# A change to a kernel

A Trainium2 kernel in raw Bass. Each change is traced through the code before it is run; then its result is given, and at the end why.

## The inputs

From the reference program:

~~~python
kernel_name = 'mk_metaformer_d4_conv_nchw256_r2_1d916c'
~~~

The reference program's inputs, by name, type and shape:

~~~text
x: float32 [8, 128, 32, 32]
L0_conv_w_off: float32 [27, 128, 3, 3]
L0_conv_b_off: float32 [27]
L0_conv_w_conv: float32 [128, 1152]
L0_ffn_gate_w: float32 [128, 8]
L0_ffn_gate_b: float32 [8]
L0_ffn_W1: float32 [8, 128, 256]
L0_ffn_b1: float32 [8, 256]
L0_ffn_W2: float32 [8, 256, 128]
L0_ffn_b2: float32 [8, 128]
L1_conv_weight: float32 [128, 128, 3, 3]
L1_conv_bias: float32 [128]
L1_ffn_W_gat: float32 [128, 16]
L1_ffn_att_src: float32 [4, 4]
L1_ffn_att_dst: float32 [4, 4]
L1_ffn_b_gat: float32 [16]
L1_ffn_ln_gamma: float32 [16]
L1_ffn_ln_beta: float32 [16]
L1_ffn_W1: float32 [4, 128, 256]
L1_ffn_b1: float32 [4, 256]
L1_ffn_W2: float32 [4, 256, 128]
L1_ffn_b2: float32 [4, 128]
L1_ffn_edge_index: int32 [2, 524288]
L2_conv_W_in: float32 [128, 512]
L2_conv_conv_w: float32 [256, 1, 4]
L2_conv_conv_b: float32 [256]
L2_conv_W_x: float32 [256, 40]
L2_conv_W_dt: float32 [8, 256]
L2_conv_b_dt: float32 [256]
L2_conv_A_log: float32 [256, 16]
L2_conv_D: float32 [256]
L2_conv_W_out: float32 [256, 128]
L2_ffn_router_w: float32 [8, 128]
L2_ffn_w1: float32 [8, 128, 128]
L2_ffn_b1: float32 [8, 128]
L2_ffn_w2: float32 [8, 128, 128]
L2_ffn_b2: float32 [8, 128]
L3_conv_W: float32 [128, 128, 3, 3]
L3_ffn_gate_w: float32 [128, 8]
L3_ffn_gate_b: float32 [8]
L3_ffn_w1: float32 [8, 128, 512]
L3_ffn_b1: float32 [8, 512]
L3_ffn_w2: float32 [8, 512, 128]
L3_ffn_b2: float32 [8, 128]
~~~

## The kernel

This version passes the check below. Parts that the changes do not touch are left out, as marked.

~~~python
from contextlib import ExitStack
import numpy as np
import concourse.bass as bass
from concourse import mybir
FP32 = mybir.dt.float32
I32 = mybir.dt.int32
U32 = mybir.dt.uint32
BF16 = mybir.dt.bfloat16
ALU = mybir.AluOpType
ACT = mybir.ActivationFunctionType
AX = mybir.AxisListType
P = 128
IMAGES, SIDE = 8, 32
POS = SIDE * SIDE
TOKENS = IMAGES * POS
BLK = 512
BLOCKS = TOKENS // BLK
TILES = TOKENS // P
PADDED = SIDE + 2
TAPS = 9
HUGE = 1.0e30
class Link:
    def __init__(self, eng, sem, base=0, apart=False):
        self.eng, self.sem, self.base, self.n, self.apart = eng, sem, base, 0, apart
    def __call__(self, ins):
        self.n += 1
        ins.then_inc(self.sem, 1)
        self.eng.wait_ge(self.sem, self.base + self.n)
        if self.apart:
            self.eng.nop(nofuse=True)
class Core:
    def __init__(self, nc, a, ctx):
        self.nc, self.a, self.ctx, self.sems = nc, a, ctx, []
# ... lines 34 to 41 stand in the diff
    def sem(self, name):
        self.sems.append(self.nc.alloc_semaphore(name=name))
        return self.sems[-1]
    def release(self):
        self.nc.clear_and_free_semaphores(self.sems)
        self.nc.all_engine_barrier()
        self.sems = []
    def image(self, b):
        return self.pad[:, :].rearrange("p (b y x) -> p b y x", b=IMAGES, y=PADDED)[:, b, :, :]
def start(K):
    nc, a = K.nc, K.a
    x_in, const = K.sem("x_in"), K.sem("constants_in")
    with nc.Block() as block:
        @block.sync
        def _(sp):
            for b in range(IMAGES):
                sp.dma_start(K.x[:, b * POS:(b + 1) * POS], a["x"][b].rearrange("c y x -> c (y x)")).then_inc(x_in, 16)
            sp.dma_start(K.ident[:, :], a["identity"]).then_inc(const, 16)
            sp.wait_ge(x_in, 16 * IMAGES)
            sp.wait_ge(const, 16)
# ... lines 62 to 68 stand in the diff
    with nc.Block() as block:
        @block.sync
        def _(sp):
            for b in range(IMAGES):
                sp.dma_start(a["out"][b].rearrange("c y x -> c (y x)"), K.x[:, b * POS:(b + 1) * POS]).then_inc(stored, 16)
            sp.wait_ge(stored, 16 * IMAGES)
# ... lines 75 to 148 stand in the diff
        rhs = K.image(i)[:, 16 * h + ky:16 * h + ky + 16, kx:kx + SIDE]
        last = pe.matmul(out, weights[:, t, :], rhs, start=(t == 0), stop=(t == TAPS - 1))
    return last
def conv_residual(K, tag, weight, bias=None):
    nc = K.nc
    loaded, w_ready, conv_done, added = K.sem(tag + "_w_loaded"), K.sem(tag + "_w_ready"), K.sem(tag + "_conv_done"), K.sem(tag + "_added")
    chain = K.sem(tag + "_chain")
    extreme, reduced = K.sem(tag + "_extreme"), K.sem(tag + "_reduced")
    with ExitStack() as ctx:
# ... lines 158 to 160 left out
        acc = K.bank[0:2]
        with nc.Block() as block:
            @block.sync
            def _(sp):
                sp.dma_start(w[:, :, :], weight).then_inc(loaded, 16)
                if bias is not None:
                    sp.dma_start(bt[:, :], bias).then_inc(loaded, 16)
            @block.gpsimd
            def _(pool):
                if bias is not None:
                    pool.wait_ge(extreme, 1)
                    pool.partition_all_reduce(s[:, 2:4], s[:, 0:2], P, bass.bass_isa.ReduceOp.max).then_inc(reduced, 1)
            @block.tensor
            def _(pe):
                pe.wait_ge(w_ready, 1)
                with pe.Fori(0, IMAGES) as i:
                    for h in range(2):
                        pe.wait_ge(added, i * 2 + h + 1)
                        conv_taps(pe, K, i, h, acc[h][:, :], w).then_inc(conv_done, 1)
            @block.vector
            def _(dve):
# ... lines 182 to 185 left out
                else:
                    link = Link(dve, chain)
                    flat = w[:, :, :].rearrange("p t o -> p (t o)")
# ... lines 189 to 203 left out
                    dve.tensor_scalar(flat, flat, s[:, 5:6], s[:, 4:5], ALU.subtract, ALU.mult).then_inc(w_ready, 1)
                dve.sem_inc(added, 2)
                with dve.Fori(0, IMAGES) as i:
                    for h in range(2):
                        dve.wait_ge(conv_done, i * 2 + h + 1)
                        blk = K.x[:, bass.ds(i * POS + h * BLK, BLK)]
                        dve.scalar_tensor_tensor(blk, acc[h][:, :], bt[:, 0:1], blk, ALU.add, ALU.add).then_inc(added, 1)
DY_ROWS, DX_ROWS, MASK_ROWS, OFF_ROWS = 0, TAPS, 2 * TAPS, 3 * TAPS
CHUNKS = POS // P
ANCHORS = SIDE + 1
CORNERS = 4
def deformable(K, tag):
    nc, a = K.nc, K.a
    sem = lambda name: K.sem(f"{tag}_{name}")
    SLOTS = 4
# ... lines 219 to 234 stand in the diff
        neg_qy, neg_qx, b_off = sb("neg_qy", [P, CHUNKS]), sb("neg_qx", [P, 1]), sb("b_off", [P, OFF_ROWS])
        base, zero = sb("base", [P, CHUNKS, OFF_ROWS]), sb("zero", [ANCHORS, P])
        img, flat = sb("img", [P, POS]), sb("flat", [OFF_ROWS, POS])
        tok = sb("tok", [P, CHUNKS, P])
        rows = [sb(f"rows{r}", [P, TAPS, CORNERS, P]) for r in range(SLOTS)]
        sums = [sb(f"sums{j}", [P, TAPS, P]) for j in range(2)]
        zt = [sb(f"zt{j}", [P, TAPS, GROUP * P]) for j in range(2)]
        off = sb("off", [P, CHUNKS, OFF_ROWS])
        mask = sb("mask", [P, CHUNKS, TAPS])
        clip, near, over, dist = [sb(n, [P, CHUNKS, 2 * TAPS]) for n in ("clip", "near", "over", "dist")]
        whole = sb("whole", [P, CHUNKS, 2 * TAPS], I32)
# ... lines 246 to 267 stand in the diff
                        sp.dma_start(grid[1 - dy:1 - dy + SIDE, dx * SIDE, c, :], zero[0:SIDE, :]).then_inc(table_in[b % 2], 16)
# ... lines 269 to 277 stand in the diff
                for n in range(N):
                    b, k, r = n // CHUNKS, n % CHUNKS, n % SLOTS
                    if k == 0:
# ... lines 281 to 287 stand in the diff
                                                in_offset=bass.IndirectOffsetOnAxis(ap=idx[b % 2][:, k * TAPS + t:k * TAPS + t + 1], axis=0)).then_inc(rows_in[r], 16)
            @block.tensor
            def _(pe):
# ... lines 291 to 313 stand in the diff
                        pe.wait_ge(tok_out, b * HALF + q)
                    for j in range(2):
                        at = (2 * q + j) * P
# ... lines 317 to 342 stand in the diff
            @block.scalar
            def _(act):
                act.preload_act_table_set("sigmoid_and_others")
                def tokens(b, q):
# ... lines 347 to 353 stand in the diff
                        act.wait_ge(table_in[(b - 1) % 2], ((b - 1) // 2 + 1) * IMAGE_STORES)
                    act.copy(tok[:, 2 * q:2 * q + 2, :].rearrange("p k c -> p (k c)"), tok_bank[:, 0:2 * P]).then_inc(tok_out, 1)
                def masks(b):
                    act.wait_ge(off_taken, b + 1)
# ... lines 358 to 373 stand in the diff
                    if k < HALF and b + 1 < IMAGES:
                        tokens(b + 1, k)
                    if k == HALF + 1 and b + 1 < IMAGES:
                        masks(b + 1)
# ... lines 378 to 390 stand in the diff
                def take_image(b):
                    if b:
# ... lines 393 to 399 stand in the diff
                link(dve.tensor_tensor(base[:, :, :], base[:, :, :], b_off[:, :].unsqueeze(1).broadcast_to([P, CHUNKS, OFF_ROWS]), ALU.add))
                def places(b):
# ... lines 402 to 408 stand in the diff
                    dve.wait_ge(off_taken, b + 1)
                    link(dve.tensor_scalar(clip[:, :, :], at, -2.0, float(SIDE + 1), ALU.max, ALU.min))
                    link(dve.tensor_copy(whole[:, :, :], clip[:, :, :]))
                    link(dve.tensor_copy(near[:, :, :], whole[:, :, :]))
                    link(dve.tensor_tensor(over[:, :, :], near[:, :, :], clip[:, :, :], ALU.is_gt))
# ... lines 414 to 416 left out
                    if b >= 2:
                        dve.wait_ge(rows_in[SLOTS - 1], (b - 1) * (CHUNKS // SLOTS) * GATHERS)
# ... lines 419 to 422 left out
                    link(dve.tensor_scalar(over[:, :, :], dist[:, :, :], -1.0, None, ALU.add))
                    dve.tensor_scalar(hat0[:, :, :], hat0[:, :, :], -1.0, 0.0, ALU.add, ALU.min)
                    link(dve.scalar_tensor_tensor(hat1[:, :, :], over[:, :, :], -1.0, over[:, :, :], ALU.mult, ALU.max))
                    link(dve.tensor_scalar(hat1[:, :, :], hat1[:, :, :], -1.0, 0.0, ALU.add, ALU.min))
                    dve.wait_ge(masked, b + 1)
# ... lines 428 to 437 stand in the diff
                    blk = K.x[:, h * GROUP * P:(h + 1) * GROUP * P]
                    dve.tensor_tensor(blk, blk, out_bank, ALU.add).then_inc(added, 1)
                places(0)
                take_image(1)
                for n in range(N):
                    b, k, r = n // CHUNKS, n % CHUNKS, n % SLOTS
# ... lines 444 to 456 stand in the diff
                            take_image(b + 2)
                    if n % GROUP == 1 and n > GROUP:
                        residual(n // GROUP - 1)
                residual(N // GROUP - 1)
# ... lines 461 to 467 left out
def moe(K, tag, E, F, kind, names):
# ... lines 469 to 473 left out
    loaded = s("loaded")
    R = 3 * E
    with ExitStack() as ctx:
        sb = lambda n, shape, dt=FP32: ctx.enter_context(nc.sbuf_tensor(f"{tag}_{n}", shape, dt))
# ... lines 478 to 483 left out
        with ExitStack() as inner:
# ... lines 485 to 493 left out
            logits, shifted, exped, chain = s("logits"), s("shifted"), s("exped"), s("chain")
            gated, turned, copied, idx_in = s("gated"), s("turned"), s("copied"), s("idx_in")
# ... lines 496 to 528 left out
                def _(act):
                    act.wait_ge(shifted, 1)
                    act.activation(p[:, :, :], tmp[:, :, :], ACT.Exp).then_inc(exped, 1)
                    n = 0
                    for _, dst in turns:
                        for g in range(BLOCKS):
                            act.wait_ge(turned, n + 1)
                            act.copy(dst[:, g * BLK:(g + 1) * BLK], K.bank[1 + n % 2][0:R, :]).then_inc(copied, 1)
                            n += 1
# ... lines 538 to 610 left out
        gate_spread, hid_ready, act_done, hid_gated, y_ready, added, ychain = (
# ... lines 612 to 615 left out
            def _(sp):
                sp.dma_start(w2[:, :, :], w2d.rearrange("e (c f) d -> f (e c) d", f=P)).then_inc(w2_in, 16)
# ... lines 618 to 641 left out
            def _(act):
                if kind != "first":
                    act.preload_act_table_set("gelu_and_others")
                act.wait_ge(wload, 16 * 5)
                with act.Fori(0, IMAGES) as i:
                    for h in range(2):
                        n = i * 2 + h
                        for k in range(STEPS):
                            act.wait_ge(hid_ready, n * STEPS + k + 1)
                            act.activation(hid[k % 3][:, :], h_bank[k % 3][:, :], ACT.Relu if kind == "first" else ACT.Gelu, bias=b1[:, k:k + 1]).then_inc(act_done, 1)
# ... lines 652 to 684 left out
D_INNER, D_STATE, D_CONV, DT_RANK = 256, 16, 4, 8
# ... lines 686 to 697 left out
def state_space(K, tag):
    nc, a = K.nc, K.a
    sem = lambda name: K.sem(f"{tag}_{name}")
# ... lines 701 to 705 left out
    loaded, const_ready, diag_ready, chain = sem("loaded"), sem("const_ready"), sem("diag_ready"), sem("chain_act")
    xm_made, conv_made, rows_made, dt_made, gate_made, out_made = [
        sem(n) for n in ("xm_made", "conv_made", "rows_made", "dt_made", "gate_made", "out_made")]
    xm_ready, raw_ready, xs_ready, rows_ready, logged, dt_ready = [
        sem(n) for n in ("xm_ready", "raw_ready", "xs_ready", "rows_ready", "logged", "dt_ready")]
# ... lines 711 to 713 left out
        sem(n) for n in ("rows_stored", "dtx_ready", "fed", "decay_ready", "scanned", "carried")]
    c_spread, weighted_dve, weighted_pool, summed_dve, summed_pool, y_out = [
        sem(n) for n in ("c_spread", "weighted_dve", "weighted_pool", "summed_dve", "summed_pool", "y_out")]
# ... lines 717 to 726 left out
    with ExitStack() as ctx:
        sb = lambda n, shape, dt=FP32: ctx.enter_context(nc.sbuf_tensor(f"{tag}_{n}", shape, dt))
# ... lines 729 to 745 left out
        y_bank, c_bank, bank = K.bank[4:6], K.bank[6], K.bank[7]
        both = lambda t: t[:, :].unsqueeze(1).broadcast_to([P, HALVES, BLK])
        piece = lambda c: slice(c * BLK, (c + 1) * BLK)
        grid = lambda t: t.rearrange("p (y x) -> p y x", x=SIDE)
        with nc.Block() as block:
            @block.sync
            def _(sp):
# ... lines 753 to 760 left out
                def image(i):
                    for d in range(DIRECTIONS):
                        g, j = i * DIRECTIONS + d, d % 2
                        sp.wait_ge(rows_stored, (g + 1) * 16)
                        for k in range(UNITS):
# ... lines 766 to 769 left out
                            if m >= 0 and m % D_STATE in POOL_STATES:
                                n = by_pool(0, m)
                                sp.wait_ge(weighted_pool, by_pool(g, m) + 1)
                                row = D_STATE + m % D_STATE
# ... lines 774 to 782 left out
            def _(pool):
# ... lines 784 to 803 left out
                def image(i, first=False):
# ... lines 805 to 843 left out
            def _(pe):
# ... lines 845 to 885 left out
                def image(i, first=False):
# ... lines 887 to 1148 left out
LANE = 128
CHUNK = P * LANE
EC = EDGES // CHUNK
# ... lines 1152 to 1154 left out
ROW = HEADS * (1 + EXPERTS1)
STATE = HEADS * (2 + EXPERTS1)
NODE_BITS, EDGE_BITS, LANE_BITS = 13, 19, 7
# ... lines 1158 to 1173 left out
    low = 1 << bit
# ... lines 1175 to 1183 left out
        last = dve.tensor_tensor(b[:, :, d, :, 1, :], x, z, ALU.min if d else ALU.max)
# ... lines 1185 to 1187 left out
    sem = lambda name: K.sem(f"{tag}_{name}")
    loaded, steps, turned, moved = sem("edges_loaded"), sem("steps"), sem("turned"), sem("moved")
# ... lines 1190 to 1198 left out
            def _(sp):
                for j in range(2):
                    sp.dma_start(raw[j][:, :], a["L1_ffn_edge_index"][j].rearrange("(p f) -> p f", p=P)).then_inc(loaded, 16)
                sp.dma_start(sign[:, :], a["sort_sign"]).then_inc(loaded, 16)
                sp.wait_ge(zeros_made, 1)
                for table in tables:
                    n, width = EDGES // P // ZERO_ROWS, ZERO_ROWS * table.shape[1]
                    sp.dma_start(table.rearrange("(p n e) f -> p n (e f)", p=P, n=n), zeros[:, 0:width].unsqueeze(1).broadcast_to([P, n, width])).then_inc(cleared, 16)
                sp.wait_ge(cleared, 16 * len(tables))
            @block.gpsimd
            def _(pool):
                pool.memset(zeros, 0.0).then_inc(zeros_made, 1)
# ... lines 1211 to 1241 left out
            def _(act):
                cur, turns = 0, 0
                for what, layout, bit, direction, k in plan:
                    if what == "turn":
                        for q in (2, 3):
                            act.wait_ge(turned, 4 * turns + q + 1)
                            move(act, True, layout, k, q, keys[1 - cur]).then_inc(moved, 1)
                        turns += 1
                    cur = 1 - cur
# ... lines 1251 to 1283 left out
def graph_attention(K, tag):
    nc, a = K.nc, K.a
    sem = lambda name: K.sem(f"{tag}_{name}")
# ... lines 1287 to 1290 left out
    with ExitStack() as ctx:
        sb = lambda n, shape, dt=FP32: ctx.enter_context(nc.sbuf_tensor(f"{tag}_{n}", shape, dt))
# ... lines 1293 to 1296 left out
        with ExitStack() as outer:
# ... lines 1298 to 1301 left out
            with ExitStack() as inner:
                keys = [inner.enter_context(nc.sbuf_tensor(f"{tag}_keys{j}", [P, COLS], FP32)) for j in range(2)]
# ... lines 1304 to 1311 left out
        sb = lambda n, shape, dt=FP32: ctx.enter_context(K.nc.sbuf_tensor(f"{tag}_{n}", shape, dt))
        self.src_idx, self.dstf, self.node_rows, self.dst_rows = src_idx, dstf, node_rows, dst_rows
        self.idx = [sb(f"idx{j}", [P, LANE + 1], I32) for j in range(2)]
        self.rows = [sb(f"rows{j}", [P, LANE, HEADS, 1 + EXPERTS1]) for j in range(2)]
# ... lines 1316 to 1327 left out
def busy_chunks(eng, chunks, known=None):
# ... lines 1329 to 1331 left out
def count_edges(K, tag, keys, lo, src_idx, dstf, count, first, end, chunks, sources):
    nc, a = K.nc, K.a
    sem = lambda name: K.sem(f"{tag}_{name}")
    chain, loaded, hot_ready, hot_used, bank_free, added, summed = sem("chain"), sem("loaded"), sem("hot_ready"), sem("hot_used"), sem("bank_free"), sem("added"), sem("summed")
    all_ones, counted_real, chunks_known = sem("all_ones"), sem("counted_real"), sem("chunks_known")
    G = 16
# ... lines 1338 to 1340 left out
        sb = lambda n, shape, dt=FP32: ctx.enter_context(nc.sbuf_tensor(f"{tag}_{n}", shape, dt))
        hi = keys
        iota, below = sb("iota", [P, P]), sb("below", [P, P])
        ones, zero = sb("ones", [P, P]), sb("zero", [P, TILES])
# ... lines 1345 to 1349 left out
            def _(sp):
                sp.dma_start(iota[:, :], a["column_number"]).then_inc(loaded, 16)
                sp.dma_start(below[:, :], a["strictly_below"]).then_inc(loaded, 16)
            @block.gpsimd
            def _(pool):
                for j in range(2):
                    pool.wait_ge(sources.idx_ready, j + 1)
                    pool.nop(nofuse=True)
                    sources.gather(pool, j)
# ... lines 1359 to 1429 left out
def node_tables(K, tag, h, asrc, adst, node_rows, dst_rows):
    nc, a = K.nc, K.a
    sem = lambda name: K.sem(f"{tag}_{name}")
    loaded, made, chain, stored = sem("loaded"), sem("made"), sem("chain"), sem("stored")
    HE = HEADS * EXPERTS1
    with ExitStack() as ctx:
        sb = lambda n, shape, dt=FP32: ctx.enter_context(nc.sbuf_tensor(f"{tag}_{n}", shape, dt))
# ... lines 1437 to 1440 left out
            def _(sp):
                sp.dma_start(w[:, :], a["L1_ffn_W_gat"]).then_inc(loaded, 16)
                sp.dma_start(att[:, :, :], a["L1_ffn_att"]).then_inc(loaded, 16)
                sp.wait_ge(chain, 6)
                sp.dma_start(node_rows.rearrange("(t p) f -> p t f", p=P), h[:, :, :, :].rearrange("p t a b -> p t (a b)")).then_inc(stored, 16)
                sp.dma_start(dst_rows.rearrange("(t p) f -> p t f", p=P), adst[:, :, :]).then_inc(stored, 16)
                sp.wait_ge(stored, 16 * 2)
            @block.tensor
            def _(pe):
                pe.wait_ge(loaded, 32)
                for t in range(TILES):
                    last = pe.matmul(K.pair[0][:, t * HE:(t + 1) * HE], K.pad[:, t * P:(t + 1) * P], w[:, :], start=True, stop=True)
                last.then_inc(made, 1)
# ... lines 1454 to 1467 left out
    sem = lambda name: K.sem(f"{tag}_{name}")
    chain, placed = sem("chain"), sem("placed")
# ... lines 1470 to 1474 left out
            def _(dve):
                link = Link(dve, chain)
                link(dve.tensor_scalar(t[:, :], count[:, :], 0.0, float(SCAT_SKIP), ALU.is_equal, ALU.mult))
                link(dve.tensor_tensor(idx[:, :], t[:, :], first[:, :], ALU.add))
            @block.gpsimd
            def _(pool):
                pool.wait_ge(chain, 2)
                for n in range(TILES):
                    pool.indirect_dma_start(out=dst_at_start, out_offset=bass.IndirectOffsetOnAxis(ap=idx[:, n:n + 1], axis=0),
                                            in_=adst[:, n, :], in_offset=None, bounds_check=EDGES - 1, oob_is_err=False).then_inc(placed, 16)
                pool.wait_ge(placed, 16 * TILES)
def edge_pass(K, tag, dstf, dst_at_start, edge_rows, runs, chunks, sources):
    nc = K.nc
    sem = lambda name: K.sem(f"{tag}_{name}")
    W = 1 + EXPERTS1
    rows, begin, rows_in, first_in = sources.rows, sources.begin, sources.rows_in, sources.first_in
    start_in, used, chain = [sem("start_in0"), sem("start_in1")], sem("used"), sem("chain")
    exp_in, exp_out, stored = sem("exp_in"), sem("exp_out"), [sem("stored0"), sem("stored1")]
    with ExitStack() as ctx:
        sb = lambda n, shape, dt=FP32: ctx.enter_context(nc.sbuf_tensor(f"{tag}_{n}", shape, dt))
# ... lines 1495 to 1537 left out
            def _(act):
                busy = busy_chunks(act, chunks)
                with act.Fori(0, EC // 2) as i:
                    for j in range(2):
                        c = i * 2 + j
                        with act.If(busy > c):
                            act.wait_ge(exp_in, c + 1)
                            act.activation(ex[j][:, :, :, :], ex[j][:, :, :, :], ACT.Exp).then_inc(exp_out, 1)
                        with act.Else():
                            act.nop()
# ... lines 1548 to 1599 left out
def join_runs(K, tag, runs, run_rows):
    nc = K.nc
    sem = lambda name: K.sem(f"{tag}_{name}")
    turned, taken, chain, exp_in, exp_out, back, laid, stored = (
        sem("turned"), sem("taken"), sem("chain"), sem("exp_in"), sem("exp_out"), sem("back"), sem("laid"), sem("stored"))
    with ExitStack() as ctx:
        t = [ctx.enter_context(nc.sbuf_tensor(f"{tag}_{n}", [ROW, RUNS], FP32)) for n in ("top", "sums", "firsts", "lasts")]
        run_top = ctx.enter_context(nc.sbuf_tensor(f"{tag}_run_top", [ROW, RUNS + 1], FP32))
        top, sums, firsts, lasts = t
# ... lines 1609 to 1664 left out
            def _(sp):
                sp.wait_ge(laid, 2)
                sp.dma_start(run_rows.rearrange("(c p) a -> p c a", p=P), runs[:, :, 0:2, :].rearrange("p c s a -> p c (s a)")).then_inc(stored, 16)
                sp.wait_ge(stored, 16)
def node_scores(K, tag, count, first, end, h, asrc, adst, edge_rows, run_rows):
    nc, a = K.nc, K.a
    sem = lambda name: K.sem(f"{tag}_{name}")
    chain, loaded, idx_ready, ends_in, runs_in, exp_in, exp_out, root_in, root_out = [
        sem(n) for n in ("chain", "loaded", "idx_ready", "ends_in", "runs_in", "exp_in", "exp_out", "root_in", "root_out")]
    W, HE = 1 + EXPERTS1, HEADS * EXPERTS1
    with ExitStack() as ctx:
        sb = lambda n, shape, dt=FP32: ctx.enter_context(nc.sbuf_tensor(f"{tag}_{n}", shape, dt))
# ... lines 1677 to 1679 left out
        er, cr = sb("edge", [P, TILES, HEADS, 1 + W]), sb("run", [P, TILES, 2, HEADS, W])
        top, w = sb("top", [P, TILES, HEADS]), sb("w", [P, 3, TILES, HEADS])
        agg, sq = sb("agg", [P, TILES, HE]), sb("sq", [P, TILES, HE])
        epsilon = sb("epsilon", [P, 1])
        with nc.Block() as block:
            @block.sync
            def _(sp):
                sp.dma_start(gat[:, :, :], a["L1_ffn_gat"]).then_inc(loaded, 16)
            @block.gpsimd
            def _(pool):
                pool.wait_ge(idx_ready, 2)
                for t in range(TILES):
                    pool.indirect_dma_start(out=er[:, t, :, :].rearrange("p a b -> p (a b)"), out_offset=None, in_=edge_rows,
                                            in_offset=bass.IndirectOffsetOnAxis(ap=end_idx[:, t:t + 1], axis=0)).then_inc(ends_in, 16)
                    pool.indirect_dma_start(out=cr[:, t, :, :, :].rearrange("p s a b -> p (s a b)"), out_offset=None, in_=run_rows,
                                            in_offset=bass.IndirectOffsetOnAxis(ap=run_idx[:, t:t + 1], axis=0)).then_inc(runs_in, 16)
            @block.scalar
            def _(act):
                act.wait_ge(exp_in, 1)
                act.activation(w[:, :, :, :], w[:, :, :, :], ACT.Exp).then_inc(exp_out, 1)
                act.wait_ge(root_in, 1)
                act.activation(stat2[:, :], stat2[:, :], ACT.Sqrt, bias=epsilon[:, 0:1], scale=1.0 / HE).then_inc(root_out, 1)
# ... lines 1702 to 1755 left out
        K = Core(nc, a, ctx)
# ... lines 1757 to 1781 left out
    w_off, b_off = v["L0_conv_w_off"].transpose(1, 2, 3, 0).reshape(P, TAPS, 3 * TAPS), v["L0_conv_b_off"]
# ... lines 1783 to 1785 left out
    for to, src, at in ((DY_ROWS, 0, y), (DX_ROWS, TAPS, x), (MASK_ROWS, 2 * TAPS, 0 * x)):
# ... lines 1787 to 1827 left out
~~~

## The check

Each version is built for the chip and then run in the instruction-level simulator with its race detector on. The run must end, and the outputs must be finite and agree with the reference within bounds. A version can fail by a data race, a semaphore race, a deadlock, NaN or inf, wrong values, a read of memory that it has not written, or a refusal by the build. The simulator fills memory that was never written with NaN and refuses most reads of bytes that still belong to an earlier tile.

## Change 1, to the kernel above

~~~diff
--- before.py
+++ after.py
@@ -34,8 +34,8 @@
         self.x = ctx.enter_context(nc.sbuf_tensor("x_act", [P, TOKENS], FP32))
         self.pad = ctx.enter_context(nc.sbuf_tensor("normed", [P, IMAGES * PADDED * PADDED], FP32))
         self.ident = ctx.enter_context(nc.sbuf_tensor("identity", [P, P], FP32))
-        self.ones = ctx.enter_context(nc.sbuf_tensor("ones_row", [1, P], FP32))
         self.mean = ctx.enter_context(nc.sbuf_tensor("mean_matrix", [P, P], FP32))
+        self.centre = ctx.enter_context(nc.sbuf_tensor("centre_matrix", [P, P], FP32))
         self.scores = ctx.enter_context(nc.sbuf_tensor("scores", [P, TILES, 4], FP32))
         self.pair = [ctx.enter_context(nc.psum_tensor(f"banks{i}", [P, 2 * BLK], FP32)) for i in range(4)]
         self.bank = [self.pair[i // 2][:, (i % 2) * BLK:(i % 2 + 1) * BLK] for i in range(8)]
@@ -62,7 +62,8 @@
         @block.vector
         def _(dve):
             dve.memset(K.mean[:, :], 1.0 / P)
-            dve.memset(K.ones[:, :], 1.0)
+            dve.wait_ge(const, 16)
+            dve.tensor_scalar(K.centre[:, :], K.ident[:, :], -1.0 / P, None, ALU.add)
 def finish(K):
     nc, a = K.nc, K.a
     stored = K.sem("stored")
@@ -75,74 +76,64 @@
 def layernorm(K, tag, eps, padded):
     nc = K.nc
     sem = lambda name: K.sem(f"{tag}_{name}")
-    mean_ready, centred, squared, var_ready, row_ready = sem("mean_ready"), sem("centred"), sem("squared"), sem("var_ready"), sem("row_ready")
-    dealt, rooted, inverted, gathered, spread, normed, zeroed = (
-        sem("dealt"), sem("rooted"), sem("inverted"), sem("gathered"), sem("spread"), sem("normed"), sem("zeroed"))
-    TURN = 4
-    def columns(i, h):
-        return bass.ds(i * (TURN * BLK) + h * BLK, BLK)
-    def view(i, h):
+    centred, squared, var_ready, logged, inverted, normed, eps_set = (
+        sem("centred"), sem("squared"), sem("var_ready"), sem("logged"), sem("inverted"), sem("normed"), sem("eps_set"))
+    PAIRS = 2
+    TURNS = BLOCKS // (2 * PAIRS)
+    def columns(i, q, h):
+        return bass.ds(i * (PAIRS * POS) + q * POS + h * BLK, BLK)
+    def view(i, q):
         if padded:
-            return K.image(i * 2 + h // 2)[:, 1 + 16 * (h % 2):17 + 16 * (h % 2), 1:1 + SIDE]
-        return K.pad[:, columns(i, h)]
+            return K.image(i * PAIRS + q)[:, 1:1 + SIDE, 1:1 + SIDE]
+        return K.pad[:, bass.ds(i * (PAIRS * POS) + q * POS, POS)]
     def grid(t):
         return t.rearrange("p (y x) -> p y x", x=SIDE) if padded else t
     with ExitStack() as ctx:
-        sq = [ctx.enter_context(nc.sbuf_tensor(f"{tag}_sq{h}", [P, BLK], FP32)) for h in range(TURN)]
-        row = ctx.enter_context(nc.sbuf_tensor(f"{tag}_row", [1, TOKENS], FP32))
-        deal = ctx.enter_context(nc.sbuf_tensor(f"{tag}_deal", [P, TILES + 1], FP32))
-        mean, var, scale = K.bank[0:4], K.bank[4:8], K.bank[0:4]
+        sq = [ctx.enter_context(nc.sbuf_tensor(f"{tag}_sq{q}", [P, POS], FP32)) for q in range(PAIRS)]
+        root = [ctx.enter_context(nc.sbuf_tensor(f"{tag}_root{q}", [P, POS], FP32)) for q in range(PAIRS)]
+        epsilon = ctx.enter_context(nc.sbuf_tensor(f"{tag}_eps", [P, 1], FP32))
+        centre, var = K.pair[0:2], K.pair[2:4]
         with nc.Block() as block:
-            @block.sync
-            def _(sp):
-                sp.wait_ge(row_ready, BLOCKS)
-                sp.dma_start(deal[:, 0:TILES], row[:, :].rearrange("o (p t) -> o p t", p=P)).then_inc(dealt, 16)
-                sp.wait_ge(inverted, 1)
-                sp.dma_start(row[:, :].rearrange("o (p t) -> o p t", p=P), deal[:, 0:TILES]).then_inc(gathered, 16)
             @block.tensor
             def _(pe):
-                with pe.Fori(0, BLOCKS // TURN) as i:
-                    for h in range(TURN):
-                        pe.matmul(mean[h][:, :], K.mean[:, :], K.x[:, columns(i, h)], start=True, stop=True).then_inc(mean_ready, 1)
-                    for h in range(TURN):
-                        pe.wait_ge(squared, i * TURN + h + 1)
-                        pe.matmul(var[h][0:1, :], K.mean[:, 0:1], sq[h][:, :], start=True, stop=True).then_inc(var_ready, 1)
-                pe.wait_ge(gathered, 16)
-                with pe.Fori(0, BLOCKS // TURN) as i:
-                    for h in range(TURN):
-                        pe.wait_ge(normed, i * TURN + h + 1)
-                        pe.nop()
-                        pe.matmul(scale[h][:, :], K.ones[0:1, :], row[:, columns(i, h)], start=True, stop=True).then_inc(spread, 1)
+                with pe.Fori(0, TURNS) as i:
+                    for q in range(PAIRS):
+                        pe.wait_ge(normed, i * PAIRS + q + 1)
+                        for h in range(2):
+                            last = pe.matmul(centre[q][:, h * BLK:(h + 1) * BLK], K.centre[:, :], K.x[:, columns(i, q, h)], start=True, stop=True)
+                        last.then_inc(centred, 1)
+                    for q in range(PAIRS):
+                        pe.wait_ge(squared, i * PAIRS + q + 1)
+                        for h in range(2):
+                            last = pe.matmul(var[q][:, h * BLK:(h + 1) * BLK], K.mean[:, :], sq[q][:, h * BLK:(h + 1) * BLK], start=True, stop=True)
+                        last.then_inc(var_ready, 1)
             @block.scalar
             def _(act):
-                act.preload_act_table_set("sqrt_and_others")
-                with act.Fori(0, BLOCKS // TURN) as i:
-                    for h in range(TURN):
-                        act.wait_ge(centred, i * TURN + h + 1)
-                        act.activation(grid(sq[h][:, :]), view(i, h), ACT.Square).then_inc(squared, 1)
-                    for h in range(TURN):
-                        act.wait_ge(var_ready, i * TURN + h + 1)
-                        act.activation(row[:, columns(i, h)], var[h][0:1, :], ACT.Copy).then_inc(row_ready, 1)
-                act.wait_ge(dealt, 16)
-                act.wait_ge(zeroed, 1)
-                act.activation(deal[:, 0:TILES], deal[:, 0:TILES], ACT.Sqrt, bias=deal[:, TILES:TILES + 1]).then_inc(rooted, 1)
+                act.preload_act_table_set("natural_log_exp_and_others")
+                act.wait_ge(eps_set, 1)
+                with act.Fori(0, TURNS) as i:
+                    for q in range(PAIRS):
+                        act.wait_ge(centred, i * PAIRS + q + 1)
+                        act.activation(sq[q][:, :], centre[q][:, :], ACT.Square).then_inc(squared, 1)
+                    for q in range(PAIRS):
+                        act.wait_ge(var_ready, i * PAIRS + q + 1)
+                        act.activation(root[q][:, :], var[q][:, :], ACT.Ln, bias=epsilon[:, 0:1]).then_inc(logged, 1)
+                    for q in range(PAIRS):
+                        act.wait_ge(logged, i * PAIRS + q + 1)
+                        act.activation(root[q][:, :], root[q][:, :], ACT.Exp, scale=-0.5).then_inc(inverted, 1)
             @block.vector
             def _(dve):
-                dve.memset(deal[:, TILES:TILES + 1], eps).then_inc(zeroed, 1)
+                dve.sem_inc(normed, PAIRS)
+                dve.memset(epsilon[:, :], eps).then_inc(eps_set, 1)
                 if padded:
-                    dve.memset(K.pad[:, :], 0.0).then_inc(zeroed, 1)
-                    dve.wait_ge(zeroed, 2)
-                dve.sem_inc(normed, TURN)
-                with dve.Fori(0, BLOCKS // TURN) as i:
-                    for h in range(TURN):
-                        dve.wait_ge(mean_ready, i * TURN + h + 1)
-                        dve.tensor_tensor(view(i, h), grid(K.x[:, columns(i, h)]), grid(mean[h][:, :]), ALU.subtract).then_inc(centred, 1)
-                dve.wait_ge(rooted, 1)
-                dve.reciprocal(deal[:, 0:TILES], deal[:, 0:TILES]).then_inc(inverted, 1)
-                with dve.Fori(0, BLOCKS // TURN) as i:
-                    for h in range(TURN):
-                        dve.wait_ge(spread, i * TURN + h + 1)
-                        dve.tensor_tensor(view(i, h), view(i, h), grid(scale[h][:, :]), ALU.mult).then_inc(normed, 1)
+                    borders = K.pad[:, :].rearrange("p (b y x) -> p b y x", b=IMAGES, y=PADDED)
+                    for edge in (0, PADDED - 1):
+                        dve.memset(borders[:, :, edge, :], 0.0)
+                        dve.memset(borders[:, :, 1:PADDED - 1, edge], 0.0)
+                with dve.Fori(0, TURNS) as i:
+                    for q in range(PAIRS):
+                        dve.wait_ge(inverted, i * PAIRS + q + 1)
+                        dve.tensor_tensor(view(i, q), grid(centre[q][:, :]), grid(root[q][:, :]), ALU.mult).then_inc(normed, 1)
 def conv_taps(pe, K, i, h, out, weights):
     for t in range(TAPS):
         ky, kx = t // 3, t % 3
@@ -219,16 +210,18 @@
     N = IMAGES * CHUNKS
     HALF = CHUNKS // 2
     GROUP = 2
+    THIRDS = 3
+    LAST = CORNERS - 1
     IMAGE_STORES = 16 * CORNERS * (CHUNKS + 2)
     GATHERS = 16 * TAPS
     tables = [nc.dram_tensor(f"{tag}_table{b}", (ANCHORS * ANCHORS, CORNERS * P), FP32, kind="Internal").ap() for b in range(IMAGES)]
-    loaded, zero_made = sem("loaded"), sem("zero_made")
+    w_off_in, loaded, zero_made = sem("w_off_in"), sem("loaded"), sem("zero_made")
     img_ready, off_conved, off_flat, off_made, off_taken, masked, idx_ready, weights = (
         sem("img_ready"), sem("off_conved"), sem("off_flat"), sem("off_made"), sem("off_taken"), sem("masked"), sem("idx_ready"), sem("weights"))
     tok_turned, tok_out, table_in = sem("tok_turned"), sem("tok_out"), [sem(f"table_in{j}") for j in range(2)]
     rows_in = [sem(f"rows_in{r}") for r in range(SLOTS)]
-    scaled, low_done, summed, turned, z_out, conved, added, chain = (
-        sem("scaled"), sem("low_done"), sem("summed"), sem("turned"), sem("z_out"), sem("conved"), sem("added"), sem("chain"))
+    scaled, corner_in, summed, turned, z_out, conved, added, chain = (
+        sem("scaled"), sem("corner_in"), sem("summed"), sem("turned"), sem("z_out"), sem("conved"), sem("added"), sem("chain"))
     with ExitStack() as ctx:
         sb = lambda n, shape, dt=FP32: ctx.enter_context(nc.sbuf_tensor(f"{tag}_{n}", shape, dt))
         w_off, w_conv = sb("w_off", [P, TAPS, OFF_ROWS]), sb("w_conv", [P, TAPS * P])
@@ -246,22 +239,25 @@
         hat0, hat1 = sb("hat0", [P, CHUNKS, 2 * TAPS]), sb("hat1", [P, CHUNKS, 2 * TAPS])
         line = sb("line", [P, CHUNKS, TAPS])
         idx = [sb(f"idx{j}", [P, CHUNKS * TAPS], I32) for j in range(2)]
-        w_top = [sb(f"w_top{j}", [P, CHUNKS, TAPS, 2]) for j in range(2)]
-        eight, ninth = K.pair[0][:, :].rearrange("p (t n) -> p t n", n=P), K.bank[2][:, 0:P]
-        out_bank, tok_bank, off_conv = K.bank[3][:, 0:GROUP * P], K.bank[4], K.bank[5][0:OFF_ROWS, :]
-        off_bank = K.bank[6][:, 0:CHUNKS * OFF_ROWS].rearrange("p (k r) -> p k r", r=OFF_ROWS)
-        w_low = [K.bank[7][:, j * 256:j * 256 + CHUNKS * TAPS * 2].rearrange("p (k t x) -> p k t x", t=TAPS, x=2) for j in range(2)]
+        weight = [sb(f"weight{j}", [P, CHUNKS, TAPS, CORNERS]) for j in range(2)]
+        acc = [K.bank[g][:, 0:THIRDS * P].rearrange("p (t d) -> p t d", d=P) for g in range(THIRDS)]
+        z_bank = [K.bank[3 + j][:, 0:THIRDS * P].rearrange("p (t n) -> p t n", n=P) for j in range(2)]
+        out_bank, tok_bank, off_conv = K.bank[5][:, 0:GROUP * P], K.bank[6], K.bank[7][0:OFF_ROWS, :]
+        off_bank = K.bank[7][:, 0:CHUNKS * OFF_ROWS].rearrange("p (k r) -> p k r", r=OFF_ROWS)
+        grids = [table.rearrange("(y x) (c d) -> y x c d", x=ANCHORS, d=P) for table in tables]
+        def store(eng, b, k, c):
+            y0, x0 = 4 * k + 1 - c // 2, 1 - c % 2
+            eng.dma_start(grids[b][y0:y0 + 4, x0:x0 + SIDE, c, :], tok[:, k, :]).then_inc(table_in[b % 2], 16)
         with nc.Block() as block:
             @block.sync
             def _(sp):
-                for to, src in ((w_off, "L0_conv_w_off"), (w_conv, "L0_conv_w_conv")):
-                    sp.dma_start(to[:, :, :] if to is w_off else to[:, :], a[src]).then_inc(loaded, 16)
-                for to, src in ((neg_qy, "neg_qy"), (neg_qx, "neg_qx")):
+                sp.dma_start(w_off[:, :, :], a["L0_conv_w_off"]).then_inc(w_off_in, 16)
+                for to, src in ((neg_qy, "neg_qy"), (neg_qx, "neg_qx"), (w_conv, "L0_conv_w_conv")):
                     sp.dma_start(to[:, :], a[src]).then_inc(loaded, 16)
                 sp.dma_start(b_off[:, :], a["L0_conv_b_off"].rearrange("r o -> o r").broadcast_to([P, OFF_ROWS])).then_inc(loaded, 16)
                 sp.wait_ge(zero_made, 1)
                 for b in range(IMAGES):
-                    grid = tables[b].rearrange("(y x) (c d) -> y x c d", x=ANCHORS, d=P)
+                    grid = grids[b]
                     for c in range(CORNERS):
                         dy, dx = c // 2, c % 2
                         sp.dma_start(grid[dy * SIDE, :, c, :], zero[:, :]).then_inc(table_in[b % 2], 16)
@@ -269,9 +265,8 @@
                     for q in range(HALF):
                         sp.wait_ge(tok_out, b * HALF + q + 1)
                         for k in (2 * q, 2 * q + 1):
-                            for c in range(CORNERS):
-                                y0, x0 = 4 * k + 1 - c // 2, 1 - c % 2
-                                sp.dma_start(grid[y0:y0 + 4, x0:x0 + SIDE, c, :], tok[:, k, :]).then_inc(table_in[b % 2], 16)
+                            for c in range(CORNERS if b else 2):
+                                store(sp, b, k, c)
             @block.gpsimd
             def _(pool):
                 pool.memset(zero[:, :], 0.0).then_inc(zero_made, 1)
@@ -281,7 +276,7 @@
                         pool.wait_ge(idx_ready, b + 1)
                         pool.wait_ge(table_in[b % 2], (b // 2 + 1) * IMAGE_STORES)
                     if n >= SLOTS:
-                        pool.wait_ge(summed, n - SLOTS + 1)
+                        pool.wait_ge(summed, THIRDS * (n - SLOTS + 1))
                     pool.nop(nofuse=True)
                     for t in range(TAPS):
                         pool.indirect_dma_start(out=rows[r][:, t, :, :].rearrange("p c d -> p (c d)"), out_offset=None, in_=tables[b],
@@ -291,23 +286,22 @@
                 def offsets(b, h):
                     if h or b:
                         pe.wait_ge(off_flat, 2 * b + h)
+                    if h == 0 and b:
+                        pe.wait_ge(off_taken, b)
                     for t in range(TAPS):
                         at = K.image(b)[:, 16 * h + t // 3:16 * h + t // 3 + 16, t % 3:t % 3 + SIDE]
                         last = pe.matmul(off_conv, w_off[:, t, :], at, start=(t == 0), stop=(t == TAPS - 1))
                     last.then_inc(off_conved, 1)
-                def turn_offsets(b, h):
-                    pe.wait_ge(off_flat, 2 * b + h + 1)
-                    if b:
-                        pe.wait_ge(off_taken, b)
-                    for k in range(HALF):
-                        at = (h * HALF + k) * P
-                        last = pe.transpose(off_bank[:, h * HALF + k, :], flat[:, at:at + P], K.ident[0:OFF_ROWS, 0:OFF_ROWS])
+                def turn_offsets(b):
+                    pe.wait_ge(off_flat, 2 * b + 2)
+                    for k in range(CHUNKS):
+                        last = pe.transpose(off_bank[:, k, :], flat[:, k * P:(k + 1) * P], K.ident[0:OFF_ROWS, 0:OFF_ROWS])
                     last.then_inc(off_made, 1)
                 def front(b, q):
-                    if q in (1, 2):
-                        turn_offsets(b, q - 1)
                     if q in (0, 1):
                         offsets(b, q)
+                    if q == 2:
+                        turn_offsets(b)
                     if q == 0:
                         pe.wait_ge(img_ready, b + 1)
                     if b * HALF + q:
@@ -317,26 +311,28 @@
                         last = pe.transpose(tok_bank[:, j * P:(j + 1) * P], img[:, at:at + P], K.ident[:, :])
                     last.then_inc(tok_turned, 1)
                 def contract(h):
-                    pe.wait_ge(z_out, GROUP * h + GROUP)
+                    pe.wait_ge(z_out, THIRDS * GROUP * (h + 1))
                     if h:
                         pe.wait_ge(added, h)
                     for t in range(TAPS):
                         last = pe.matmul(out_bank, w_conv[:, t * P:(t + 1) * P], zt[h % 2][:, t, :], start=(t == 0), stop=(t == TAPS - 1))
                     last.then_inc(conved, 1)
-                pe.wait_ge(loaded, 80)
+                pe.wait_ge(w_off_in, 16)
                 for q in range(HALF):
                     front(0, q)
+                pe.wait_ge(loaded, 64)
                 for n in range(N):
                     b, k = n // CHUNKS, n % CHUNKS
                     if k < HALF and b + 1 < IMAGES:
                         front(b + 1, k)
-                    pe.wait_ge(summed, n + 1)
-                    if n:
-                        pe.wait_ge(z_out, n)
-                    for t in range(TAPS):
-                        to = eight[:, t, :] if t < TAPS - 1 else ninth
-                        last = pe.transpose(to, sums[n % 2][:, t, :], K.ident[:, :])
-                    last.then_inc(turned, 1)
+                    for g in range(THIRDS):
+                        m = THIRDS * n + g
+                        pe.wait_ge(summed, m + 1)
+                        if m >= 2:
+                            pe.wait_ge(z_out, m - 1)
+                        for j in range(THIRDS):
+                            last = pe.transpose(z_bank[m % 2][:, j, :], sums[n % 2][:, THIRDS * g + j, :], K.ident[:, :])
+                        last.then_inc(turned, 1)
                     if n % GROUP == 0 and n:
                         contract(n // GROUP - 1)
                 contract(N // GROUP - 1)
@@ -347,7 +343,7 @@
                     if q in (0, 1):
                         act.wait_ge(off_conved, 2 * b + q + 1)
                         if b and q == 0:
-                            act.wait_ge(off_made, 2 * b)
+                            act.wait_ge(off_made, b)
                         act.copy(flat[:, q * BLK:(q + 1) * BLK], off_conv).then_inc(off_flat, 1)
                     act.wait_ge(tok_turned, b * HALF + q + 1)
                     if b and q == 0:
@@ -358,16 +354,27 @@
                     if b:
                         act.wait_ge(weights, b)
                     act.activation(mask[:, :, :], off[:, :, MASK_ROWS:MASK_ROWS + TAPS], ACT.Sigmoid).then_inc(masked, 1)
-                def turned_out(n):
-                    h = n // GROUP
-                    act.wait_ge(turned, n + 1)
+                def first_corner(n, g):
+                    b, k, r = n // CHUNKS, n % CHUNKS, n % SLOTS
+                    if n:
+                        act.wait_ge(summed, THIRDS * (n - 1) + g + 1)
+                    for j in range(THIRDS):
+                        t = THIRDS * g + j
+                        last = act.mul(acc[g][:, j, :], rows[r][:, t, 0, :], weight[b % 2][:, k, t, 0:1])
+                    last.then_inc(scaled, 1)
+                def turned_out(n, g):
+                    m, h = THIRDS * n + g, n // GROUP
+                    act.wait_ge(turned, m + 1)
                     if h >= 2:
                         act.wait_ge(conved, h - 1)
                     at = slice((n % GROUP) * P, (n % GROUP + 1) * P)
-                    act.copy(zt[h % 2][:, 0:TAPS - 1, at], eight)
-                    act.copy(zt[h % 2][:, TAPS - 1, at], ninth).then_inc(z_out, 1)
+                    act.copy(zt[h % 2][:, THIRDS * g:THIRDS * (g + 1), at], z_bank[m % 2]).then_inc(z_out, 1)
                 for q in range(HALF):
                     tokens(0, q)
+                    act.wait_ge(tok_out, q + 1)
+                    for k in (2 * q, 2 * q + 1):
+                        for c in (2, 3):
+                            store(act, 0, k, c)
                 masks(0)
                 for n in range(N):
                     b, k, r = n // CHUNKS, n % CHUNKS, n % SLOTS
@@ -378,13 +385,12 @@
                     if k == 0:
                         act.wait_ge(weights, b + 1)
                     act.wait_ge(rows_in[r], (n // SLOTS + 1) * GATHERS)
-                    for t in range(TAPS):
-                        for x in range(2):
-                            last = act.mul(rows[r][:, t, x, :], rows[r][:, t, x, :], w_top[b % 2][:, k, t, x:x + 1])
-                    last.then_inc(scaled, 1)
-                    if n:
-                        turned_out(n - 1)
-                turned_out(N - 1)
+                    for g in range(THIRDS):
+                        first_corner(n, g)
+                        if n:
+                            turned_out(n - 1, g)
+                for g in range(THIRDS):
+                    turned_out(N - 1, g)
             @block.vector
             def _(dve):
                 link = Link(dve, chain)
@@ -393,7 +399,7 @@
                         dve.wait_ge(tok_turned, b * HALF)
                     dve.tensor_copy(img[:, :].rearrange("p (y x) -> p y x", x=SIDE), K.image(b)[:, 1:1 + SIDE, 1:1 + SIDE]).then_inc(img_ready, 1)
                 take_image(0)
-                dve.wait_ge(loaded, 80)
+                dve.wait_ge(loaded, 64)
                 dve.tensor_scalar(base[:, :, DY_ROWS:DY_ROWS + TAPS], neg_qy[:, :].unsqueeze(2).broadcast_to([P, CHUNKS, TAPS]), -1.0, None, ALU.mult)
                 dve.tensor_scalar(base[:, :, DX_ROWS:DX_ROWS + TAPS], neg_qx[:, :].unsqueeze(2).broadcast_to([P, CHUNKS, TAPS]), -1.0, None, ALU.mult)
                 link(dve.memset(base[:, :, MASK_ROWS:MASK_ROWS + TAPS], 0.0))
@@ -402,7 +408,7 @@
                     j = b % 2
                     at = off[:, :, 0:2 * TAPS]
                     y, x = slice(DY_ROWS, DY_ROWS + TAPS), slice(DX_ROWS, DX_ROWS + TAPS)
-                    dve.wait_ge(off_made, 2 * b + 2)
+                    dve.wait_ge(off_made, b + 1)
                     if b:
                         dve.wait_ge(masked, b)
                     dve.tensor_tensor(off[:, :, :], off_bank, base[:, :, :], ALU.add).then_inc(off_taken, 1)
@@ -428,10 +434,10 @@
                     dve.tensor_tensor(hat0[:, :, y], hat0[:, :, y], mask[:, :, :], ALU.mult)
                     link(dve.tensor_tensor(hat1[:, :, y], hat1[:, :, y], mask[:, :, :], ALU.mult))
                     if b >= 2:
-                        dve.wait_ge(scaled, (b - 1) * CHUNKS)
-                    for to, hy in ((w_top[j][:, :, :, :], hat0), (w_low[j], hat1)):
-                        for n, hx in enumerate((hat0, hat1)):
-                            last = dve.tensor_tensor(to[:, :, :, n], hy[:, :, y], hx[:, :, x], ALU.mult)
+                        dve.wait_ge(scaled, THIRDS * CHUNKS * (b - 1))
+                    for c in range(CORNERS):
+                        hy, hx = (hat0, hat1)[c // 2], (hat0, hat1)[c % 2]
+                        last = dve.tensor_tensor(weight[j][:, :, :, c], hy[:, :, y], hx[:, :, x], ALU.mult)
                     last.then_inc(weights, 1)
                 def residual(h):
                     dve.wait_ge(conved, h + 1)
@@ -444,13 +450,21 @@
                     if k == 0:
                         dve.wait_ge(weights, b + 1)
                     dve.wait_ge(rows_in[r], (n // SLOTS + 1) * GATHERS)
-                    low = rows[r][:, :, 2:4, :]
-                    dve.tensor_tensor(low, low, w_low[b % 2][:, k, :, :].unsqueeze(3).broadcast_to([P, TAPS, 2, P]), ALU.mult).then_inc(low_done, 1)
-                    dve.wait_ge(low_done, n + 1)
-                    dve.wait_ge(scaled, n + 1)
-                    if n >= 2:
-                        dve.wait_ge(turned, n - 1)
-                    dve.tensor_reduce(sums[n % 2][:, :, :], rows[r][:, :, :, :].rearrange("p t c d -> p t d c"), AX.X, ALU.add).then_inc(summed, 1)
+                    for g in range(THIRDS):
+                        m = THIRDS * n + g
+                        dve.wait_ge(scaled, m + 1)
+                        if n >= 2:
+                            dve.wait_ge(turned, m - 2 * THIRDS + 1)
+                        for c in range(1, CORNERS):
+                            for j in range(THIRDS):
+                                t = THIRDS * g + j
+                                if c > 1:
+                                    dve.wait_ge(corner_in, (m * (LAST - 1) + c - 2) * THIRDS + j + 1)
+                                to = acc[g][:, j, :] if c < LAST else sums[n % 2][:, t, :]
+                                last = dve.scalar_tensor_tensor(to, rows[r][:, t, c, :], weight[b % 2][:, k, t, c:c + 1], acc[g][:, j, :], ALU.mult, ALU.add)
+                                if c < LAST:
+                                    last.then_inc(corner_in, 1)
+                        last.then_inc(summed, 1)
                     if k == HALF and b + 1 < IMAGES:
                         places(b + 1)
                         if b + 2 < IMAGES:
~~~

### Trace

**Step 1. Hunks in order.**
- Core: `ones` [1,P] goes and `centre` [P,P] comes.
- start: DVE waits `const` and builds `K.centre` from `K.ident`.
- layernorm: rewritten with `K.pair[0:2]` as centre, `K.pair[2:4]` as var, `sq`/`root`/`epsilon`, and Ln then Exp.
- deformable, top: `THIRDS`, `LAST`, `w_off_in`, `corner_in`. `low_done` goes.
- buffers: `weight` replaces `w_top`/`w_low`. PSUM: `acc` in banks 0-2, `z_bank` in 3-4, out 5, tok 6, `off_conv` and `off_bank` both in 7.
- sync: the `loaded` total becomes 64, and image 0 corners 2 and 3 move to the Act queue.
- pool: `summed` threshold times 3.
- PE: one `turn_offsets` per image, transposes in thirds, `z_out` per third.
- Act: `first_corner`, `turned_out(n, g)`, and table stores.
- DVE: the `loaded`, `off_made` and `scaled` thresholds change, and the corner sum is a chain of `scalar_tensor_tensor`.

**Step 2. start.** Does `K.centre` read an unloaded identity? `dve.wait_ge(const, 16)` precedes it, and `const` gets exactly one DMA of 16. The value is I - 1/128, which is symmetric, so its use as stationary operand gives x minus the mean. `K.ones` has no remaining reader in printed lines; omitted lines cannot be checked.

**Step 3. layernorm, ordering.** TURNS = 16 // 4 = 4. `normed` starts at 2.
- At i=0 PE waits for 1 and 2, both met. At i=1, q=0 it waits for 3, which is the DVE multiply of (0,0). That multiply follows `inverted`, which follows Square's read of the same pair, so overwriting `centre[0]` is ordered. At i=3, q=1 it waits for 8, which is (2,1).
- `var[q]` at i=1 follows `squared` 3+q. Act issued that Square after waiting `logged`, so the old Ln read is finished.
- `sq[q]` is rewritten after Act saw `var_ready` of the prior turn.
- `root[q]` at i=1 is written after `var_ready`(1,q), which follows `centred`(1,q) and so `normed`(0,q). The DVE read is over.
- Exp in place waits `logged`.

**Step 4. layernorm, operands and coverage.** Each matmul writes 512 columns, one bank. The DVE multiply has one PSUM input and one SBUF input. The Act free size of 1024 is legal. Ln and Exp share a set, as the Trainium skill's "ScalarE: Activation LUTs" states. Border memsets cover rows 0 and 33, plus columns 0 and 33 for rows 1 to 32; the interior 1..32 is written by `view`. No border byte of a padded image stays stale. `epsilon` is guarded by `eps_set`.

**Step 5. Space in deformable.** `weight` takes 2 x 1152 bytes where `w_top` took 2 x 576. The growth is 1152 bytes, which is small, and layernorm shrinks. Every PSUM view fits its bank: 384, 256 and 216 columns, and 512 for `off_conv`.

**Step 6. Bank 7 shared.** Can `off_conv` overwrite `off_bank` before DVE reads it? For image b+1, `offsets(b+1, 0)` waits `off_flat` 2b+2 and `off_taken` b+1, and the latter is DVE's read. In the other direction, `turn_offsets(b)` waits `off_flat` 2b+2, so both Act copies are done. `flat` is rewritten after `off_made` b. These orders hold.

**Step 7. Table stores from two queues.** Image 0 totals 8 zero stores, 16 from SP and 16 from Act: 40 x 16 = 640 = IMAGE_STORES. Could image 2's increments stand in for a late Act store? SP reaches image 2 only after `tok_out` 8, and Act issued `tok_out` 5 only after `table_in[0]` reached 640. That excludes it. Act waits `tok_out` q+1 before its own DMA reads `tok`.

**Step 8. Loads.** neg_qy, neg_qx, w_conv and b_off give 64. PE waits 64 before `contract` and `w_off_in` 16 before `offsets`.

**Step 9. DVE corner chain.** Six `corner_in` increments occur per m. At m=0, c=2, j=0 the wait is 1; c=3, j=2 waits 6. At m=1, c=2, j=0 it waits 7, its own c=1 write. `turned` at n=2, g=0 (m=6) waits 1, the transpose of the third last using that part of `sums[0]`. `acc[g]` passes from Act to DVE by `scaled` and back by `summed`. The counts agree.

**Step 10. PE thirds against Act's loop.** PE at each n runs `front(b + 1, k)` first where `k < HALF` and `b + 1 < IMAGES`, then three thirds, with
`if m >= 2: pe.wait_ge(z_out, m - 1)`.
By hand at n=0:
- `front(1, 0)`: `offsets(1,0)` raises `off_conved` to 3 (two came from `front(0,0)` and `front(0,1)`), and `tok_turned` becomes 5.
- g=0, m=0 and g=1, m=1: no `z_out` wait.
- g=2, m=2: waits `z_out` >= 1.

Who supplies `z_out` 1? Only `turned_out(0, 0)` does. Act at n=0 runs `tokens(1, 0)`, the weights and rows waits, and `first_corner(0, g)` for three g. `if n:` skips `turned_out`. So `turned_out(0, 0)` belongs to Act's n=1.

**Step 11. What Act does first at n=1.** Before its g loop stands `if k < HALF and b + 1 < IMAGES: tokens(b + 1, k)`, which is `tokens(1, 1)`. With q=1 it executes `act.wait_ge(off_conved, 2 * b + q + 1)`, i.e. 4. Can 4 come from elsewhere? `off_conved` is raised only in `offsets`, and the fourth is `offsets(1, 1)`, inside `front(1, 1)`, which PE runs at the start of n=1. PE is still at n=0, g=2.

The cycle is: PE at m=2 waits `z_out` 1; Act's `turned_out(0,0)` stands behind `tokens(1,1)`; that waits `off_conved` 4; PE issues it only after m=2. Waits block their own queue in order, and no other engine increments either semaphore. Timing does not matter.

**Step 12. Was the earlier form free of this?** There PE at n waited `z_out` n, supplied by `turned_out(n-1)` in Act's n, whose tokens need only `front` of the same n, already issued. The lag of two thirds moved the need into Act's next iteration. At n=0 it is met at once.

**Step 13. Is the point reached?** PE gets past m=0 and m=1 if `summed` 1 and 2 arrive. `front(1,0)` needs `off_taken` 1, from `places(0)`, fed by `off_made` 1 and `masked` 1, and `img_ready` 2 from `take_image(1)` after `tok_turned` 4. All are available. Gathers for n=0 to 3 have no `summed` wait. DVE finishes n=0, and the stall follows.

**Step 14. Weighing.** Layernorm, bank 7, the table stores and the corner chain hold in the printed lines. The one fault found is a circular wait between PE and Act, certain on every schedule, in the first image of the first layer's deformable block. The forecast is a deadlock: PE halted on `z_out` 1 and Act on `off_conved` 4, before any wrong value could be compared.

Verdict before the run: it deadlocks (chance of passing: 3 in 100).

### Result

The version deadlocked.

~~~text
DeadlockException: Deadlock detected!
simulate(): machine quiescent with 56 timeline(s) still parked — deadlock:
  core 0 I-2502: parked on SemWait { wait: SyncWait { sync_type: semaphore, id: 132, ant_name: Some("l0c_z_out"), wait_mode: sem_ge_imm, wait_value: Some(1), wait_reg: None }, receive_overhead_ns: 29 }
  core 0 I-272: parked on SemWait { wait: SyncWait { sync_type: semaphore, id: 121, ant_name: Some("l0c_tok_out"), wait_mode: sem_ge_imm, wait_value: Some(6), wait_reg: None }, receive_overhead_ns: 0 }
  core 0 I-4142: parked on SemWait { wait: SyncWait { sync_type: semaphore, id: 113, ant_name: Some("l0c_off_conved"), wait_mode: sem_ge_imm, wait_value: Some(4), wait_reg: None }, receive_overhead_ns: 8 }
[cut]
~~~

## Trying a fix

Steps 10 and 11 found it: I-2502 waits for `l0c_z_out` 1 and I-113's message line is not needed beyond `l0c_off_conved` 4; `l0c_tok_out` 6 starves behind it. The message is cut. Act must run `turned_out(n - 1, g)` before `tokens(b + 1, k)`.

~~~diff
--- before.py
+++ after.py
@@ -379,6 +379,4 @@
                 for n in range(N):
                     b, k, r = n // CHUNKS, n % CHUNKS, n % SLOTS
-                    if k < HALF and b + 1 < IMAGES:
-                        tokens(b + 1, k)
                     if k == HALF + 1 and b + 1 < IMAGES:
                         masks(b + 1)
@@ -390,4 +388,6 @@
                         if n:
                             turned_out(n - 1, g)
+                    if k < HALF and b + 1 < IMAGES:
+                        tokens(b + 1, k)
                 for g in range(THIRDS):
                     turned_out(N - 1, g)
~~~

Act's thirds at n now need only PE's thirds of n - 1, so `z_out` 3n + 1 arrives before Act asks for `front` of n + 1. `front(b + 1, k)` then needs from Act `off_flat` (for k below 3) and `tok_out`, raised by the end of Act's n - 1, which precedes it. No count or buffer changes, and the waits guarding `flat`, `tok` and the tables stay. A race in the later corner chain, hidden so far, is the remaining risk. Chance of passing: 84 in 100.

The patched version passed the check.

The passing run confirms that moving `tokens(b + 1, k)` removes the circular wait; the patched version was not run on a chip. It cures the fault, and gives up only the tokens' place ahead of the corner work in Act's queue. The cause's "I-113" is wrong: 113 is the semaphore's id, and I-4142 waits. Nor do Act's thirds need "only" PE's: `first_corner` also waits on `summed`, after `rows_in`.

## Why change 1 failed

Each engine meets its waits in program order, and in the printed lines neither `z_out` nor `off_conved` has another source. Before the change Act also ran its tokens first, but PE at n waited for `z_out` n, and of PE's work Act's tokens of that n needed nothing after the `front` already issued. The "only" in step 12 leaves out their wait on `table_in` at `q == 0`, which SP's stores met. A chip would hang as well; the Trainium skill's "Debugging Trainium Hangs" lists unsatisfiable semaphore waits as a cause.

The trace in hindsight. Steps 10 and 11 decided it, and step 12 gives what protected the earlier form, apart from its "only". The patched version leaves layernorm, bank 7, the two-queue stores and the corner chain as they were, so its pass supports steps 3, 6, 7 and 9 in the simulator, though no run tested those hunks alone. Step 2 left open whether an omitted line still reads `K.ones`; the build succeeded and the patched version passed, which settles that. Step 13 is wrong if it has `masked` 1 feed `off_taken` 1: `places(0)` raises `off_taken` before it waits for `masked` 1, and `masks(0)` itself waits for `off_taken` 1. The stall is reached all the same.

To carry over. When a handshake between two engines' loops changes its step or its lag, find for each new wait the partner's loop trip that supplies it. Then list every wait the partner meets before it supplies that one, and check that none needs, directly or through another engine, work the waiting engine issues later.
